# A change to a kernel

A Trainium2 kernel in Tile. Each change is traced through the code before it is run; then its result is given, and at the end why.

## The inputs

From the reference program:

~~~python
kernel_name = 'mk_conv_seq_d4_conv_nchw192_388dd7'
~~~

The reference program's inputs, by name, type and shape:

~~~text
x: float32 [4, 192, 64, 64]
L0_conv_ln_g: float32 [192]
L0_conv_ln_b: float32 [192]
L0_conv_m1_in_w: float32 [768, 192]
L0_conv_m1_conv_w: float32 [384, 4]
L0_conv_m1_conv_b: float32 [384]
L0_conv_m1_x_w: float32 [44, 384]
L0_conv_m1_dt_w: float32 [384, 12]
L0_conv_m1_dt_b: float32 [384]
L0_conv_m1_A_log: float32 [384, 16]
L0_conv_m1_D: float32 [384]
L0_conv_m1_out_w: float32 [192, 384]
L0_conv_m2_in_w: float32 [768, 192]
L0_conv_m2_conv_w: float32 [384, 4]
L0_conv_m2_conv_b: float32 [384]
L0_conv_m2_x_w: float32 [44, 384]
L0_conv_m2_dt_w: float32 [384, 12]
L0_conv_m2_dt_b: float32 [384]
L0_conv_m2_A_log: float32 [384, 16]
L0_conv_m2_D: float32 [384]
L0_conv_m2_out_w: float32 [192, 384]
L1_conv_ln1_g: float32 [192]
L1_conv_ln1_b: float32 [192]
L1_conv_in_proj_w: float32 [768, 192]
L1_conv_conv1d_w: float32 [384, 1, 3]
L1_conv_conv1d_b: float32 [384]
L1_conv_x_proj_w: float32 [44, 384]
L1_conv_dt_proj_w: float32 [384, 12]
L1_conv_dt_proj_b: float32 [384]
L1_conv_A_log: float32 [384, 16]
L1_conv_Dskip: float32 [384]
L1_conv_out_proj_w: float32 [192, 384]
L1_conv_dw_w: float32 [192, 1, 3, 3]
L1_conv_bn_g: float32 [192]
L1_conv_bn_b: float32 [192]
L1_conv_bn_mean: float32 [192]
L1_conv_bn_var: float32 [192]
L1_conv_ln2_g: float32 [192]
L1_conv_ln2_b: float32 [192]
L1_conv_mlp_w1: float32 [768, 192]
L1_conv_mlp_b1: float32 [768]
L1_conv_mlp_w2: float32 [192, 768]
L1_conv_mlp_b2: float32 [192]
L2_conv_w1: float32 [48, 192]
L2_conv_gamma: float32 [48]
L2_conv_beta: float32 [48]
L2_conv_running_mean: float32 [48]
L2_conv_running_var: float32 [48]
L2_conv_w2: float32 [1728, 48]
L2_conv_b2: float32 [1728]
L2_conv_bias: float32 [192]
L3_conv_norm1_g: float32 [192]
L3_conv_norm1_b: float32 [192]
L3_conv_w_sed: float32 [16, 192, 192]
L3_conv_proj_w: float32 [192, 192]
L3_conv_proj_b: float32 [192]
L3_conv_norm2_g: float32 [192]
L3_conv_norm2_b: float32 [192]
L3_conv_fc1_w: float32 [192, 768]
L3_conv_fc1_b: float32 [768]
L3_conv_fc2_w: float32 [768, 192]
L3_conv_fc2_b: float32 [192]
~~~

## The kernel

This version passes the check below. Parts that the changes do not touch are left out, as marked.

~~~python
# ... lines 1 to 5 stand in the diff
import concourse.tile as tile
from concourse import mybir
from concourse._compat import with_exitstack
from concourse.bass_utils import run_bass_kernel_spmd
from concourse.masks import make_identity
F32 = mybir.dt.float32
AF = mybir.ActivationFunctionType
ALU = mybir.AluOpType
AX = mybir.AxisListType
PSUM = bass.MemoryType.PSUM
DRAM = bass.MemoryType.DRAM
NB = 4
C = 192
CP = 96
HW = 64
L = HW * HW
DI = 384
ND = DI // 128
NS = 16
RK = 12
HID = 768
NH = HID // 128
T = 512
NT = L // T
NQ = 12
EPS = 1e-5
WIN = 4
# ... lines 33 to 45 stand in the diff
    def add(self, name, a):
        shape = a.shape[1:]
        n = int(np.prod(shape))
        assert a.shape[0] == self.parts
        self.at[name] = (self.width, shape)
        self.arrays.append(a.reshape(self.parts, n))
        self.width += n
    def array(self):
        return np.ascontiguousarray(np.concatenate(self.arrays, axis=1))
    def views(self, t):
        out = {}
        for name, (at, shape) in self.at.items():
            v = t[:, at : at + int(np.prod(shape))]
            if len(shape) == 2:
                v = v.rearrange("p (a b) -> p a b", a=shape[0])
            elif len(shape) == 3:
                v = v.rearrange("p (a b c) -> p a b c", a=shape[0], b=shape[1])
            out[name] = v
        return out
def chunked(a, p):
    a = a.reshape((a.shape[0] // p, p) + a.shape[1:])
    return np.moveaxis(a, 0, 1)
# ... lines 68 to 74 stand in the diff
            return x
        h = len(x) // 2
        return np.concatenate([conj(x[:h]), -x[h:]])
    def mult(a, b):
        n = len(a)
        if n == 1:
            return a * b
        h = n // 2
        a1, a2, b1, b2 = a[:h], a[h:], b[:h], b[h:]
        return np.concatenate(
            [mult(a1, b1) - mult(conj(b2), a2), mult(b2, a1) + mult(a2, conj(b1))]
# ... lines 86 to 91 stand in the diff
        self.ready = [0] * n
        self.now = 0
    def add(self, lane, gen):
        self.lanes[lane].append(gen)
    def tick(self):
        self.now += 1
        for n, lane in enumerate(self.lanes):
            if lane and self.now >= self.ready[n]:
                try:
                    self.ready[n] = self.now + next(lane[0])
                except StopIteration:
                    lane.popleft()
    def until(self, done):
        while not done():
            self.tick()
    def drain(self):
        self.until(lambda: not any(self.lanes))
class Piece:
    def __init__(self, pe=0.0, wait=0, after=(), burst=False, bank=False, lock=False):
        self.pe, self.wait, self.after, self.burst = pe, wait, after, burst
        self.bank, self.lock = bank, lock
class Behind:
    BANKS = 2
    def __init__(self, psum, tile, act, dve, lanes=4):
        self.psum, self.tile, self.act, self.dve = psum, tile, act, dve
        self.lanes = [deque() for _ in range(lanes)]
        self.says = [None] * lanes
        self.ready = [0] * lanes
        self.now, self.held, self.budget, self.pending = 0, 0, 0.0, []
        self.locked = False
    def add(self, lane, gen, said=None):
        self.lanes[lane].append((gen, said or Piece(1.7, bank=True)))
    def bank(self, shape, name):
        self.held += 1
        return self.psum.tile(shape, F32, name=name, tag="mm")
    def later(self, fn, dve=False, bank=True):
        done = [False]
        self.pending.append((self.now + (self.dve if dve else self.act), fn, done, bank))
        return done
    def issue(self, everything=False):
        keep = []
        for entry in self.pending:
# ... lines 134 to 138 left out
            else:
                keep.append(entry)
        self.pending = keep
    def try_lane(self, n, edge, force=False, idle=True):
        lane = self.lanes[n]
        if not lane:
            return None
        if self.says[n] is None:
            self.says[n] = lane[0][1]
            self.ready[n] = self.now + self.says[n].wait
# ... lines 149 to 153 left out
        if not force and (self.now < self.ready[n] or (p.burst and not edge)):
            return None
        self.locked |= p.lock
        try:
            said = next(lane[0][0])
            self.says[n] = said
            self.ready[n] = self.now + said.wait
        except StopIteration:
            lane.popleft()
            self.says[n] = None
        return p
    def tick(self, edge):
        self.now += 1
        self.issue()
        self.budget = min(self.budget + self.tile, self.tile)
        n = 0
        while n < len(self.lanes):
            p = self.try_lane(n, edge, idle=self.budget > 0)
            if p is None:
                n += 1
                continue
            self.budget -= p.pe
            if p.burst:
                edge = False
            if p.pe:
                n = 0
    def force(self, until):
        while not until():
            self.now += 1
            self.issue(True)
            if not any(self.try_lane(n, True, True) for n in range(len(self.lanes))):
                assert until() or self.pending, "stuck"
    def drain(self):
        self.force(lambda: not any(self.lanes) and not self.pending)
class NormT:
    FIRST = dict(pe=1.7, bank=True)
    def __init__(self, nc, const, work, behind):
        self.nc, self.work, self.behind = nc, work, behind
        self.mean_w = const.tile([CP, CP], F32, name="mean_w")
        nc.vector.memset(self.mean_w, 1.0 / C)
# ... lines 194 to 199 left out
    def run(self, x, g, b, d, which):
# ... lines 201 to 205 left out
        h = behind.later(
            lambda: nc.vector.tensor_tensor(
                d, x, mean.unsqueeze(1).broadcast_to([CP, 2, T]), ALU.subtract
# ... lines 209 to 211 left out
        yield Piece(after=[h], wait=3, lock=True)
        sq = self.work.tile([CP, 2, T], F32, name="ln_sq", bufs=1)
        nc.scalar.activation(sq, d, AF.Square)
        yield Piece(2.5, wait=2, bank=True)
        var = behind.bank([128, nq], "var")
        for q in range(nq):
            for k in range(2):
                nc.tensor.matmul(
                    var[:, q : q + 1],
                    sq[:, k, bass.ts(q, 128)],
# ... lines 222 to 226 left out
        rs = self.work.tile([128, nq], F32, name="ln_rs", tag=f"ln_rs{which}", bufs=1)
# ... lines 228 to 231 left out
        yield Piece(1.3, after=[h], wait=4, bank=True)
# ... lines 233 to 241 left out
        h = behind.later(
            lambda: nc.vector.tensor_tensor(
                d, d, rb.unsqueeze(1).broadcast_to([CP, 2, T]), ALU.mult
# ... lines 245 to 247 left out
        yield Piece(after=[h], wait=3)
        for k in range(2):
            nc.scalar.activation(
                d[:, k, :], d[:, k, :], AF.Identity, scale=g[:, k : k + 1], bias=b[:, k : k + 1]
            )
class MlpT:
    def __init__(self, nc, work, w1, b1, w2, behind):
        self.nc, self.work, self.w1, self.b1, self.w2 = nc, work, w1, b1, w2
        self.behind = behind
    def run(self, x, taken, last):
        nc, behind = self.nc, self.behind
        made = []
        for m in range(NH):
# ... lines 261 to 269 left out
            made.append(
# ... lines 271 to 277 left out
        yield Piece(after=made, burst=True)
        nc.scalar.activation(h, h, AF.Gelu)
        for k in range(2):
# ... lines 281 to 292 left out
            h_last = behind.later(lambda k=k, ps=ps: last(k, ps), dve=True)
        yield Piece(after=[h_last])
# ... lines 295 to 300 left out
class Mamba:
    def __init__(
        self, nc, name, taps, ins, const, work, psum_y, psum_a, dram, ident, ex, behind, shared=()
    ):
        self.behind, self.y_free, self.shared = behind, True, shared
        self.nc, self.name, self.taps, self.ex = nc, name, taps, ex
        self.work, self.psum_y, self.psum_a = work, psum_y, psum_a
        self.dram = dram
# ... lines 309 to 333 left out
    def front(self, xn, first, u):
        nc, K, behind = self.nc, self.taps, self.behind
        raw = self.work.tile([128, ND, K - 1 + T], F32, name="raw", bufs=1)
        if first:
            nc.gpsimd.memset(self.halo, 0.0)
        nc.gpsimd.tensor_copy(raw[:, :, 0 : K - 1], self.halo)
        def project(e, to):
            ps = behind.bank([128, T], "ps_in")
            for k in range(2):
                nc.tensor.matmul(
                    ps, self.in_w[:, k, bass.ts(e, 128)], xn[:, k, :], start=(k == 0), stop=(k == 1)
                )
            return behind.later(lambda: nc.scalar.copy(to, ps))
        made = []
        for d in range(ND):
            yield Piece(1.7, bank=True)
            made.append(project(d, raw[:, d, K - 1 :]))
        halves = []
        for d in range(ND):
            for j in range(K):
                if j % 2 == 0:
                    yield Piece(1.7 if j < K - 1 else 0.85, bank=j == 0, after=made + u["free"][:1])
# ... lines 356 to 370 left out
        yield Piece(after=halves, burst=True)
        nc.scalar.activation(xc, xc, AF.Silu)
        yield Piece(2.6, bank=True, wait=2)
        ps = behind.bank([RK + 2 * NS, T], "ps_x")
# ... lines 375 to 393 left out
        yield Piece(after=halves, burst=True)
# ... lines 395 to 402 left out
        yield Piece(1.7, bank=True, after=u["free"][1:])
        u["rows"] = rows
        z = u["z"] = self.work.tile([128, ND, T], F32, name="z", bufs=2)
        made = []
# ... lines 407 to 411 left out
        yield Piece(after=made, burst=True)
        nc.scalar.activation(z, z, AF.Silu)
        u["silu"] = True
    def load(self, u, pair, i):
        t = u["rows", pair, i] = self.work.tile([128, 4, T], F32, name=("dtE", "dtxE")[i], bufs=2)
        for j in range(4):
            row = 128 * (pair // 2) + 32 * j + 16 * (pair % 2)
# ... lines 419 to 421 left out
    def spread(self, u, o):
        B = u["B", o] = self.psum_a.tile([128, T], F32, name=f"B{o}", bufs=1)
# ... lines 424 to 430 left out
            v = self.work.tile([128, T], F32, name=f"{n}{o}", bufs=2 if n == "C" else 1)
# ... lines 432 to 436 left out
    def product(self, u, k):
        apart = k in self.shared
        if apart:
            h = self.work.tile([128, 4, T], F32, name="h_apart", bufs=2)
        else:
            h = self.work.tile([128, 4, T], F32, name="h", bufs=3)
        engine, B = (self.nc.gpsimd, "Bs") if apart else (self.nc.vector, "B")
        engine.tensor_tensor(
            h, u["rows", k // 2, 1], u[B, k % 2].unsqueeze(1).broadcast_to([128, 4, T]), ALU.mult
        )
        u["h", k] = h
# ... lines 448 to 462 left out
    def read(self, u, k):
# ... lines 464 to 471 left out
    def sum(self, u, k):
        i, h = k % 4, u.pop(("h", k))
        if i == 0:
            u["ys"] = self.psum_y.tile([128, T], F32, name="y")
        for j in range(4):
            self.nc.tensor.matmul(
                u["ys"][32 * j : 32 * j + 32, :],
                self.ex.gather[:, i // 2, :],
                h[:, j, :],
                start=(i == 0),
                stop=(i == 3 and not self.shared),
                skip_group_check=bool(self.shared),
            )
        if i == 3 and self.shared:
            c = k // 4
            self.nc.tensor.matmul(
                u["ys"],
                self.skip_w[:, c, :],
                u["xc"][:, c, :],
                start=False,
                stop=True,
                skip_group_check=True,
            )
# ... lines 495 to 508 left out
class Scans:
    AHEAD = 2
# ... lines 511 to 517 left out
    def at(self, i, fn):
        self.due.setdefault(i, []).append(fn)
    def tile(self, i):
        n, r = divmod(i, 4 * NQ)
        return self.units[n][0], self.units[n][1], r // 4, r % 4
    def run(self):
        n = len(self.units) * 4 * NQ
        m, u, _, _ = self.tile(0)
# ... lines 526 to 544 left out
    def step(self, i, n):
        m, u, k, j = self.tile(i)
        _, _, first, before, after = self.units[i // (4 * NQ)]
# ... lines 548 to 551 left out
        to = i + (12 if k % 2 else 8)
        if j == 0 and to < n:
            m2, u2, k2, _ = self.tile(to)
# ... lines 555 to 560 left out
        if j == 1 and k >= NQ - 2 and i + 8 < n:
            m2, u2, _, _ = self.tile(i + 8)
            m2.spread(u2, k - (NQ - 2))
            self.behind.budget -= 0.85
        if j == 2 and i + 6 < n:
            m2, u2, k2, _ = self.tile(i + 6)
# ... lines 567 to 569 left out
        if j == 3:
            self.behind.force(lambda: ("C", k % 2) in u)
            m.read(u, k)
            if k >= NQ - 2 and i + 8 < n:
                m2, u2, _, _ = self.tile(i + 8)
                self.behind.add(0, m2.spread_C(u2, k - (NQ - 2)), Piece(0.85, bank=True))
            if i + 1 < n:
                m2, u2, k2, _ = self.tile(i + 1)
# ... lines 578 to 597 left out
    def sum(self, m, u, k):
        m.sum(u, k)
        self.behind.budget -= 1.06
def two_mambas(tc, x, gb_ap, m_ins, ex_aps, out):
    nc = tc.nc
    nq = T // 128
    with ExitStack() as ctx:
        const = ctx.enter_context(tc.tile_pool(name="l0_const", bufs=1))
        work = ctx.enter_context(tc.tile_pool(name="l0_work", bufs=2))
        dram = ctx.enter_context(tc.tile_pool(name="l0_dram", bufs=3, space=DRAM))
        psum = ctx.enter_context(tc.tile_pool(name="l0_mm", bufs=2, space=PSUM))
        psum_y = ctx.enter_context(tc.tile_pool(name="l0_y", bufs=1, space=PSUM))
        psum_a = ctx.enter_context(tc.tile_pool(name="l0_a", bufs=1, space=PSUM))
# ... lines 611 to 628 left out
        def norm(u):
# ... lines 630 to 653 left out
            for k in range(2):
# ... lines 655 to 660 left out
                h = behind.later(
                    lambda k=k, ps=ps: nc.scalar.activation(
                        xT[:, k, :], ps, AF.Identity, scale=gb[:, k, 0:1], bias=gb[:, k, 1:2]
# ... lines 664 to 666 left out
            u["normed"][0] = True
        def front(u, i):
            yield from mambas[i].front(u["xT"], u["t"] == 0, u[i])
        def back(u):
            o = work.tile([128, nq, C], F32, name="o", bufs=2)
            made = []
            for q in range(nq):
                yield Piece(2.6, bank=True, wait=0 if q else 2)
                ps = behind.bank([128, C], "ps_out")
                for i in range(2):
                    for d in range(ND):
                        nc.tensor.matmul(
# ... lines 679 to 683 left out
                            skip_group_check=True,
                        )
                for k in range(2):
                    nc.tensor.matmul(
# ... lines 688 to 692 left out
                        skip_group_check=True,
                    )
                made.append(behind.later(lambda q=q, ps=ps: nc.scalar.copy(o[:, q, :], ps)))
            mambas[0].y_free = mambas[1].y_free = True
            yield Piece(after=made)
            u["added"][0] = True
            rows = out[u["b"], bass.ts(u["t"], T), :]
            nc.sync.dma_start(rows.rearrange("(q p) c -> p q c", p=128), o)
        units = [{"b": bi, "t": t, 0: {}, 1: {}, "added": [False], "normed": [False]} for bi in range(NB) for t in range(NT)]
        stream = []
        for n, u in enumerate(units):
            following = units[n + 1] if n + 1 < len(units) else None
            def before(i, n=n, u=u, following=following):
                if i == 0 and following:
                    load(following)
                    last = [units[n - 1]["added"]] if n else []
                    behind.add(3, norm(following), Piece(wait=3, after=last))
                if following:
                    behind.add(1, front(following, i), Piece(after=[following["normed"]]))
            for i in range(2):
                stream.append(
                    (
# ... lines 715 to 718 left out
                        (lambda u=u: behind.add(2, back(u), Piece())) if i else (lambda: None),
                    )
                )
        with tc.manual_schedule():
            load(units[0])
            behind.add(3, norm(units[0]), Piece())
            for i in range(2):
                behind.add(1, front(units[0], i), Piece(after=[units[0]["normed"]]))
            Scans(nc, stream, behind).run()
            behind.drain()
def mamba_block(tc, x, p96, p96_ap, p128, p128_ap, m_in, ex_aps, out, sums):
    nc = tc.nc
    with ExitStack() as ctx:
        const = ctx.enter_context(tc.tile_pool(name="l1_const", bufs=1))
        work = ctx.enter_context(tc.tile_pool(name="l1_work", bufs=2))
        dram = ctx.enter_context(tc.tile_pool(name="l1_dram", bufs=3, space=DRAM))
        psum = ctx.enter_context(tc.tile_pool(name="l1_mm", bufs=2, space=PSUM))
        psum_y = ctx.enter_context(tc.tile_pool(name="l1_y", bufs=1, space=PSUM))
        psum_a = ctx.enter_context(tc.tile_pool(name="l1_a", bufs=1, space=PSUM))
# ... lines 738 to 746 left out
        mamba = Mamba(
            nc, "m", 3, m_in, const, work, psum_y, psum_a, dram, ln.ident, ex, behind
# ... lines 749 to 754 left out
        nc.vector.tensor_tensor(bn_s, bn_s, w["bn_g"], ALU.mult)
        nc.vector.tensor_tensor(bn_t, bn_s, w["bn_mean"], ALU.mult)
        nc.vector.tensor_tensor(bn_t, w["bn_b"], bn_t, ALU.subtract)
# ... lines 758 to 771 left out
        def norm(u):
            xn = u["xn"] = work.tile([CP, 2, T], F32, name="xn", bufs=1)
            yield from ln.run(u["x"], w["ln1_g"], w["ln1_b"], xn, 1)
        def front(u):
            yield from mamba.front(u["xn"], u["t"] == 0, u["m"])
        def back(u):
# ... lines 778 to 780 left out
            inside = slice(1, HW + 1)
# ... lines 782 to 788 left out
            made = []
            for k in range(2):
# ... lines 791 to 800 left out
                made.append(
# ... lines 802 to 812 left out
            yield Piece(after=made)
# ... lines 814 to 818 left out
        def tail(b, t):
            s = strips[b, t]
            x2 = work.tile([CP, 2, T], F32, name="x2", bufs=2)
            made = []
            for k in range(2):
# ... lines 824 to 836 left out
                made.append(
                    behind.later(
                        lambda k=k, ps=ps: nc.scalar.activation(
# ... lines 840 to 842 left out
                            scale=bn_s[:, k : k + 1],
# ... lines 844 to 847 left out
            yield Piece(after=made, burst=True)
            nc.scalar.activation(x2, x2, AF.Gelu)
# ... lines 850 to 856 left out
            xn = work.tile([CP, 2, T], F32, name="xn2", tag="xn2", bufs=1)
            yield from ln.run(x2, w["ln2_g"], w["ln2_b"], xn, 2)
            units[b * NT + t]["past"][0] = True
            taken[0] = [False]
            behind.add(3, end(b, t, x2, xn, taken[0]), Piece(1.7, bank=True, wait=2))
        def end(b, t, x2, xn, taken):
            def last(k, ps):
# ... lines 864 to 872 left out
            yield from mlp.run(xn, taken, last)
# ... lines 874 to 883 left out
        for n, u in enumerate(units):
# ... lines 885 to 890 left out
        def after(n):
            u = units[n]
            b, t = u["b"], u["t"]
            behind.add(0, back(u), Piece(after=[units[n - 3]["past"]] if n > 2 else ()))
            first = [u["done"]] + ([units[n - 3]["ended"]] if n > 2 else [])
            for t2 in ([t - 1] if t else []) + ([t] if t == NT - 1 else []):
                behind.add(2, tail(b, t2), Piece(2.6, bank=True, after=first, wait=2))
        stream = [
            (mamba, u["m"], u["t"] == 0, lambda n=n: before(n), lambda n=n: after(n))
            for n, u in enumerate(units)
        ]
        with tc.manual_schedule():
            for u in units[:3]:
                load(u)
            behind.add(1, norm(units[0]))
            behind.add(1, front(units[0]), Piece())
            behind.add(1, norm(units[1]))
            Scans(nc, stream, behind).run()
            behind.drain()
def conv_and_windows(tc, x, sums, packs, aps, out):
    nc = tc.nc
    half, ALL = (slice(0, 64), slice(64, 128)), slice(0, 128)
    W = slice(0, NWIN)
    with ExitStack() as ctx:
        ctx.enter_context(tc.manual_schedule())
        const = ctx.enter_context(tc.tile_pool(name="l2_const", bufs=1))
# ... lines 917 to 923 stand in the diff
            return packs[name].views(t)
        w = pack("b48", nc.scalar) | pack("b96", nc.scalar) | pack("bv", nc.sync)
        def load(b, i2):
            img = work.tile([128, 3, WIN * WIN, 2, HW + 2], F32, name="img", bufs=1)
            nc.gpsimd.memset(img[:, :, :, :, 0 : HW + 2 : HW + 1], 0.0)
            if i2 == 0:
                nc.gpsimd.memset(img[:, 0:2, 0, 0, 1 : HW + 1], 0.0)
            for c, parts, ch, a in PIECES:
                rows = x[b, ch, :].rearrange("p (r i c) -> p r i c", i=WIN, c=HW)
                for v in range(2):
                    i = 2 * i2 + a - 1 + v
                    dst = img[parts, c, :, v, 1 : HW + 1]
                    if i < 0:
                        nc.sync.dma_start(dst[:, 1:, :], rows[:, :-1, WIN - 1, :])
                    else:
                        nc.sync.dma_start(dst, rows[:, :, i, :])
            return img
        def weights():
            eps = const.tile([128, 1], F32, name="eps")
            nc.vector.memset(eps, EPS)
            bn_s = const.tile([C // 4, 1], F32, name="bn_s")
            bn_t = const.tile([C // 4, 1], F32, name="bn_t")
            nc.scalar.activation(bn_s, w["var"], AF.Sqrt, bias=eps[: C // 4, :])
            nc.vector.reciprocal(bn_s, bn_s)
            nc.vector.tensor_tensor(bn_s, bn_s, w["gamma"], ALU.mult)
            nc.vector.tensor_tensor(bn_t, bn_s, w["mean"], ALU.mult)
            nc.vector.tensor_tensor(bn_t, w["beta"], bn_t, ALU.subtract)
# ... lines 951 to 955 left out
            ps = bank("ps_se")[: C // 4, 0, :NB]
# ... lines 957 to 960 left out
            se = const.tile([C // 4, NB], F32, name="se")
            nc.scalar.activation(se, ps, AF.Relu, scale=bn_s, bias=bn_t)
            wt = const.tile([128, 3, 4, NB], F32, name="wt")
            w2 = work.tile([C // 4, 4, 3, 128], F32, name="w2", tag="hid", bufs=1)
            nc.scalar.dma_start(w2, aps["se_w2"])
            ps = bank("ps_wt")[:, 0, : 3 * 4 * NB].rearrange("p (c j b) -> p c j b", c=3, j=4)
            for c in range(3):
                for j in range(4):
                    nc.tensor.matmul(
                        ps[:, c, j, :], w2[:, j, c, :], se, start=True, stop=True
                    )
            nc.vector.tensor_tensor(
                wt, ps, w["b2"].unsqueeze(3).broadcast_to([128, 3, 4, NB]), ALU.add
            )
            return eps, wt
        def bank(name):
            return psum.tile([128, 2, T], F32, name=name, tag="mm")
# ... lines 978 to 1017 stand in the diff
            nc.scalar.activation(rs, var[:, :, W], AF.Sqrt, bias=eps)
            nc.vector.reciprocal(rs, rs)
# ... lines 1020 to 1037 stand in the diff
                        at = j + tap % 3
                        src = img[:, c, :, tap // 3, at : at + HW - 3 : WIN]
                        wk = wt[:, c, tap, b : b + 1]
                        if tap == 3:
# ... lines 1042 to 1143 stand in the diff
                    for s, p, cols in sides:
                        nc.tensor.matmul(
                            ps[p], w["fc2_w"][:, m, cols], h[:, m, s, :], start=(m == 0), stop=(m == NH - 1)
                        )
                nc.vector.scalar_tensor_tensor(
                    o[:, c, :, j::WIN],
                    ps.rearrange("p (r c) -> p r c", c=HW // WIN),
                    w["fc2_b"][:, c : c + 1],
                    x3[:, c, :].rearrange("p (r c) -> p r c", c=HW // WIN),
# ... lines 1153 to 1177 stand in the diff
    dram = ctx.enter_context(tc.tile_pool(name="images", bufs=1, space=DRAM))
    x1 = dram.tile([NB, L * C], F32, name="x1")
    x2 = dram.tile([NB, C, L], F32, name="x2")
    keep = ctx.enter_context(tc.tile_pool(name="keep", bufs=1))
    sums = keep.tile([CP, 2, NB * NT], F32, name="sums")
    def m_ins(name):
        return packs[name], aps[name], aps[f"{name}_in_w"], aps[f"{name}_dt_w"]
    two_mambas(
        tc,
        aps["x"],
        aps["ln_gb"],
        [m_ins("m1"), m_ins("m2")],
        (aps["spread"], aps["gather"]),
        x1.rearrange("b (t c) -> b t c", c=C),
    )
    mamba_block(
# ... lines 1194 to 1196 left out
        aps["a96"],
        packs["a128"],
        aps["a128"],
        m_ins("m"),
        (aps["spread"], aps["gather"]),
# ... lines 1202 to 1204 left out
    conv_and_windows(tc, x2, sums, packs, aps, out)
def scan_order(a):
    a = a.reshape(ND, 4, 2, 16, 2, 8)
    return a.transpose(3, 5, 0, 2, 4, 1).reshape(128, NQ, 4)
def scan_matrices():
    spread = np.zeros((RK + 2 * NS, 4, 16, 8), np.float32)
# ... lines 1211 to 1213 left out
    gather = np.zeros((16, 8, 2, 2, 16), np.float32)
# ... lines 1215 to 1217 left out
    return spread.reshape(RK + 2 * NS, 4, 128), gather.reshape(128, 2, 32)
def laid_out(inputs):
    arrays, packs = {}, {}
    def mamba(name, in_w, conv_w, conv_b, x_w, dt_w, dt_b, A_log, D, out_w):
# ... lines 1222 to 1230 left out
        ):
            p.add(n, a if n == "A_log" else chunked(a, 128))
        arrays[f"{name}_in_w"] = chunked(in_w.T, CP)
        arrays[f"{name}_dt_w"] = dt_w.T
# ... lines 1235 to 1240 left out
    arrays["x"] = inputs["x"].reshape(NB, L, C)
    ln = np.stack([inputs["L0_conv_ln_g"], inputs["L0_conv_ln_b"]], axis=1)
    arrays["ln_gb"] = chunked(ln, CP)
    i = {k[len("L1_conv_") :]: v for k, v in inputs.items() if k.startswith("L1_conv_")}
    mamba(
        "m",
        i["in_proj_w"],
        i["conv1d_w"].reshape(DI, -1),
# ... lines 1249 to 1257 left out
    for n in ("ln1_g", "ln1_b", "bn_g", "bn_b", "bn_mean", "bn_var", "ln2_g", "ln2_b"):
        p.add(n, chunked(i[n], CP))
    p.add("dw", chunked(i["dw_w"].reshape(C, 9), CP))
    p.add("w1", chunked(i["mlp_w1"].T, CP))
    p.add("b2", chunked(i["mlp_b2"], CP))
    p = packs["a128"] = Pack(128)
    p.add("b1", chunked(i["mlp_b1"], 128))
    p.add("w2", chunked(i["mlp_w2"].T, 128))
    i = {k[len("L2_conv_") :]: v for k, v in inputs.items() if k.startswith("L2_conv_")}
    i |= {k[len("L3_conv_") :]: v for k, v in inputs.items() if k.startswith("L3_conv_")}
    p = packs["b48"] = Pack(C // 4)
    for n, k in (
        ("gamma", "gamma"),
        ("beta", "beta"),
        ("mean", "running_mean"),
        ("var", "running_var"),
    ):
        p.add(n, i[k].reshape(C // 4, 1))
    arrays["se_w2"] = paired(i["w2"].reshape(C, 9, C // 4)[:, :4]).transpose(3, 2, 1, 0)
    p = packs["b96"] = Pack(CP)
    p.add("w1", chunked(i["w1"].T, CP))
    p = packs["bv"] = Pack(128)
    p.add("b2", paired(i["b2"].reshape(C, 9)[:, :4]))
    for n in ("bias", "norm1_g", "norm1_b", "proj_b", "norm2_g", "norm2_b", "fc2_b"):
# ... lines 1282 to 1297 stand in the diff
    return {n: np.ascontiguousarray(a) for n, a in arrays.items()}, packs
def kernel(**inputs):
    inputs = {k: np.asarray(v) for k, v in inputs.items()}
    arrays, packs = laid_out(inputs)
    nc = bacc.Bacc("TRN2", target_bir_lowering=False, num_devices=1)
    aps, feeds = {}, {}
    for n, a in arrays.items():
        feeds[f"in_{n}"] = a
        aps[n] = nc.dram_tensor(
            f"in_{n}", a.shape, mybir.dt.from_np(a.dtype), kind="ExternalInput"
        ).ap()
    out = nc.dram_tensor("out_0", (NB, C, HW, HW), F32, kind="ExternalOutput").ap()
    with tile.TileContext(nc) as tc:
        program(tc, aps, packs, out)
    r = run_bass_kernel_spmd(nc, [feeds], core_ids=[0])
    return r.results[0]["out_0"]
~~~

## The check

Each version is built for the chip and then run in the instruction-level simulator with its race detector on. The run must end, and the outputs must be finite and agree with the reference within bounds. A version can fail by a data race, a semaphore race, a deadlock, NaN or inf, wrong values, a read of memory that it has not written, or a refusal by the build. The simulator fills memory that was never written with NaN and refuses most reads of bytes that still belong to an earlier tile. Tile gives a tile its slot at its first write; tiles of one tag take their slots in the order in which the code first writes them, while other ready work may be reordered; a deadlock over slots is found when the kernel is built.

## Change 1, to the kernel above

~~~diff
--- before.py
+++ after.py
@@ -1,5 +1,6 @@
 from collections import deque
 from contextlib import ExitStack
+from itertools import zip_longest
 import numpy as np
 import concourse.bacc as bacc
 import concourse.bass as bass
@@ -33,13 +34,16 @@
 NPOS = WIN * WIN
 NWIN = L // NPOS
 NP = NPOS // 2
-AHEAD = 2
+FENCE = 4
+XW, X3 = 3, 3
 PIECES = (
     (0, slice(0, 128), slice(0, 128), 0),
     (1, slice(0, 64), slice(128, 192), 0),
-    (1, slice(64, 128), slice(0, 64), 1),
-    (2, slice(0, 128), slice(64, 192), 1),
+    (1, slice(64, 128), slice(128, 192), 1),
+    (2, slice(0, 128), slice(0, 128), 1),
 )
+X_SIGNS = "--+-++-+-+----++"
+W_SIGNS = "------------+-+-"
 class Pack:
     def __init__(self, parts):
         self.parts, self.arrays, self.at, self.width = parts, [], {}, 0
@@ -68,7 +72,7 @@
 def position(g, a):
     return 8 * (g // WIN) + WIN * a + g % WIN
 def paired(a):
-    return np.moveaxis(np.concatenate([a, a]).reshape((3, 128) + a.shape[1:]), 0, 1)
+    return np.stack([a[:128], np.concatenate([a[128:], a[128:]]), a[:128]], axis=1)
 def sedenion_signs():
     def conj(x):
         if len(x) == 1:
@@ -86,6 +90,15 @@
         )
     eye = np.eye(16)
     return [[int(mult(eye[i], eye[i ^ k])[k]) for k in range(16)] for i in range(16)]
+def near_convolution():
+    sign = sedenion_signs()
+    a, b = ([1 if v == "+" else -1 for v in text] for text in (X_SIGNS, W_SIGNS))
+    s, rest = [], []
+    for k in range(16):
+        row = [sign[i][k] * a[i] * b[i ^ k] for i in range(16)]
+        s.append(1 if sum(row) >= 0 else -1)
+        rest.append([i for i in range(16) if row[i] != s[k]])
+    return a, b, s, rest
 class Lanes:
     def __init__(self, n):
         self.lanes = [deque() for _ in range(n)]
@@ -917,7 +930,7 @@
         work = ctx.enter_context(tc.tile_pool(name="l2_work", bufs=2))
         dram = ctx.enter_context(tc.tile_pool(name="l2_dram", bufs=NP, space=DRAM))
         psum = ctx.enter_context(tc.tile_pool(name="l2_mm", bufs=2, space=PSUM))
-        psum_s = ctx.enter_context(tc.tile_pool(name="l2_sed", bufs=4, space=PSUM))
+        psum_s = ctx.enter_context(tc.tile_pool(name="l2_sed", bufs=2, space=PSUM))
         def pack(name, engine):
             t = const.tile([packs[name].parts, packs[name].width], F32, name=f"t_{name}")
             engine.dma_start(t, aps[name])
@@ -978,40 +991,55 @@
         first = load(0, 0)
         eps, wt = weights()
         w |= pack("bw", nc.scalar)
-        sed = []
-        for g in range(NP):
-            sed.append(const.tile([128, 3, 2 * C], F32, name=f"sed{g}"))
-            nc.scalar.dma_start(sed[g], aps["sed"][g])
+        sed = const.tile([128, 2, 16, C], F32, name="sed")
+        for i in range(2):
+            nc.scalar.dma_start(sed[:, i], aps["sed"][:, i])
         ones = const.tile([128, 1, 128], F32, name="ones")
         nc.vector.memset(ones, 1.0 / C)
-        ones = ones.broadcast_to([128, 3, 128])
-        turned = const.tile([128, 2], F32, name="turned")
-        for i, n in enumerate(("norm1_g", "norm1_b")):
-            for p, sign in zip(half, (1.0, -1.0)):
-                nc.vector.tensor_scalar_mul(turned[p, i : i + 1], w[n][p, 1:2], sign)
-        lanes = Lanes(4)
-        signs = sedenion_signs()
+        ones = ones.broadcast_to([128, 2, 128])
+        x_sign, w_sign, y_sign, rest = near_convolution()
+        flip = const.tile([128, 1], F32, name="flip")
+        twice = const.tile([128, 2], F32, name="twice")
+        for p, v in zip(half, (1.0, -1.0)):
+            nc.vector.memset(flip[p, :], v)
+            for i in range(2):
+                nc.vector.memset(twice[p, i : i + 1], v * (2.0 - 4.0 * i))
+        norm1 = {}
+        for g in range(NP):
+            key = x_sign[position(g, 0)], x_sign[position(g, 1)]
+            if key not in norm1:
+                norm1[key] = const.tile([128, 2, 3], F32, name=f"norm1_{len(norm1)}")
+                for i, n in enumerate(("norm1_g", "norm1_b")):
+                    for c, p, _, a in PIECES:
+                        nc.vector.tensor_scalar_mul(
+                            norm1[key][p, i, c : c + 1], w[n][p, c : c + 1], float(key[a])
+                        )
+        xh = const.tile([128, NP + 2, 3, NWIN], F32, name="xh")
+        at = list(range(NP))
+        spare = deque(range(NP, NP + 2))
+        w_main = const.tile([128, 16, C], F32, name="w_main")
+        w_side = const.tile([128, NP, C], F32, name="w_side")
+        lanes = Lanes(5)
         def each(outs, wt, v, cols):
             for start in (True, False):
                 for k in range(2):
                     c, p = (2 * k, ALL) if start else (1, half[k])
                     nc.tensor.matmul(
-                        outs[k], wt[p, c, cols[k]], v[p, c, :], start=start, stop=not start
+                        outs[k], wt[p, c % 2, cols[k]], v[p, c, :], start=start, stop=not start
                     )
         def full(ps):
             return [ps[:, k, W] for k in range(2)]
         def affine(o, v, g, b):
             nc.scalar.activation(o, v, AF.Identity, scale=g, bias=b)
-        def normed(v, which):
+        def normed(v, which, sq):
             mean = bank("mean")
             each(full(mean), ones, v, [ALL, ALL])
             d = work.tile([128, 3, NWIN], F32, name=f"d{which}", bufs=1)
             nc.vector.tensor_tensor(d[:, 0::2, :], v[:, 0::2, :], mean[:, :, W], ALU.subtract)
             for k, p in enumerate(half):
                 nc.vector.tensor_tensor(d[p, 1, :], v[p, 1, :], mean[p, k, W], ALU.subtract)
-            sq = work.tile([128, 3, NWIN], F32, name=f"sq{which}", bufs=1)
             nc.scalar.activation(sq, d, AF.Square)
-            yield 5
+            yield 3
             var = bank("var")
             each(full(var), ones, sq, [ALL, ALL])
             rs = work.tile([128, 2, NWIN], F32, name="rs", bufs=2)
@@ -1020,18 +1048,19 @@
             nc.gpsimd.tensor_tensor(d[:, 0::2, :], d[:, 0::2, :], rs, ALU.mult)
             for k, p in enumerate(half):
                 nc.gpsimd.tensor_tensor(d[p, 1, :], d[p, 1, :], rs[p, k, :], ALU.mult)
-            yield 12
+            yield 6
             return d
-        xw, xn, stored, outs = {}, {}, {}, {}
-        added, ready, closed = set(), set(), set()
+        xn, kept, stored, outs = {}, {}, {}, {}
+        read, ready, projected, through, closed = set(), set(), set(), set(), set()
+        turned, back = set(), set()
         def prepare(b):
             for g in range(NP):
                 i2, j = divmod(g, WIN)
                 if j == 0:
                     img = first if b == i2 == 0 else load(b, i2)
-                while b and g >= AHEAD and (b - 1, g - AHEAD) not in added:
+                while g >= XW and (b, g - XW) not in read:
                     yield 1
-                v = xw[b, g] = work.tile([128, 3, NWIN], F32, name="xw", bufs=NP + AHEAD)
+                v = work.tile([128, 3, NWIN], F32, name="xw", bufs=XW)
                 for c in range(3):
                     for tap in (3, 0, 1, 2):
                         o = v[:, c, :].rearrange("p (r c) -> p r c", c=HW // WIN)
@@ -1042,102 +1071,210 @@
                             affine(o, src, wk, w["bias"][:, c : c + 1])
                         else:
                             nc.vector.scalar_tensor_tensor(o, src, wk, o, ALU.mult, ALU.add)
-                        yield 2
-                lanes.add(3, first_norm(b, g))
-        def first_norm(b, g):
-            d = yield from normed(xw[b, g], 1)
+                        yield 1
+                kept[b, g] = dram.tile([128, 3, NWIN], F32, name="kept", bufs=2 * NP)
+                nc.sync.dma_start(kept[b, g], v)
+                lanes.add(3, first_norm(b, g, v))
+        def first_norm(b, g, v):
+            sq = work.tile([128, 3, NWIN], F32, name="sq", bufs=1)
+            d = yield from normed(v, 1, sq)
+            read.add((b, g))
             if b == 0:
-                t = xn[b, g] = work.tile([128, 4, NWIN], F32, name="xn", bufs=NP)
+                t = xn[b, g] = work.tile([128, 3, NWIN], F32, name="xn", bufs=NP)
             else:
-                t = work.tile([128, 4, NWIN], F32, name="xo", bufs=1)
+                t = sq
+            n = norm1[x_sign[position(g, 0)], x_sign[position(g, 1)]]
             for c in range(3):
-                affine(t[:, c, :], d[:, c, :], w["norm1_g"][:, c : c + 1], w["norm1_b"][:, c : c + 1])
-            affine(t[:, 3, :], d[:, 1, :], turned[:, 0:1], turned[:, 1:2])
+                affine(t[:, c, :], d[:, c, :], n[:, 0, c : c + 1], n[:, 1, c : c + 1])
             if b:
-                stored[b, g] = dram.tile([128, 4, NWIN], F32, name="ahead")
+                stored[b, g] = dram.tile([128, 3, NWIN], F32, name="ahead", bufs=NP)
                 nc.sync.dma_start(stored[b, g], t)
             ready.add((b, g))
         def fetch(b):
             for g in range(NP):
-                t = xn[b, g] = work.tile([128, 4, NWIN], F32, name="xn", bufs=NP)
+                t = xn[b, g] = work.tile([128, 3, NWIN], F32, name="xn", bufs=NP)
                 nc.sync.dma_start(t, stored.pop((b, g)))
-        def terms(k, side):
-            out, at = [], position(k, side)
-            for i in range(NP):
-                s = [signs[position(i, a)][at] for a in range(2)]
-                out += [(i, 0, 0, s[0]), (i, 1, 1 if s[0] == s[1] else 3, s[0]), (i, 2, 2, s[1])]
-            return sorted(out, key=lambda t: -t[3])
+        def butterfly(engine, s, d, a, b):
+            engine.tensor_tensor(s, a, b, ALU.add)
+            engine.tensor_tensor(d, a, b, ALU.subtract)
+        def walsh_weights():
+            for j in range(16):
+                if w_sign[j] > 0:
+                    nc.scalar.activation(sed[:, :, j, :], sed[:, :, j, :], AF.Copy, scale=-1.0)
+            def split(v, bit):
+                return v.rearrange("p (h e l) -> p e h l", e=2, l=bit * C)
+            one, two = (xh[:, 4 * i : 4 * i + 4].rearrange("p a b c -> p (a b c)") for i in range(2))
+            for i in range(2):
+                src = sed[:, i].rearrange("p j c -> p (j c)")
+                for bit, dst in ((8, one), (2, two), (1, one), (4, w_main.rearrange("p j c -> p (j c)"))):
+                    a = split(src, bit)
+                    for e, op in enumerate((ALU.add, ALU.subtract)):
+                        p, o = ALL, split(dst, bit)[:, e]
+                        if i and bit == 4:
+                            p, o = half[e], w_side[half[e]].rearrange("p (h l) c -> p h (l c)", h=2)
+                        nc.gpsimd.tensor_tensor(o, a[p, 0], a[p, 1], op)
+                        yield 1
+                    src = dst
+            turned.add("weights")
+        def both(v, to):
+            swapped = work.tile([128, NWIN], F32, name="swapped", bufs=2)
+            for k in range(2):
+                nc.scalar.copy(swapped[half[k], :], v[half[1 - k], 1, :])
+            butterfly(nc.vector, to[:, 0, :], to[:, 2, :], v[:, 0, :], v[:, 2, :])
+            nc.vector.scalar_tensor_tensor(
+                to[:, 1, :], v[:, 1, :], flip, swapped, ALU.mult, ALU.add
+            )
+        def across():
+            n = 0
+            for bit in (4, 2, 1):
+                for a in range(NP):
+                    if a & bit:
+                        continue
+                    s, d = at[a], at[a | bit]
+                    to = spare.popleft()
+                    engine = nc.gpsimd if n % 3 == 1 else nc.vector
+                    butterfly(engine, xh[:, to], xh[:, d], xh[:, s], xh[:, d])
+                    at[a] = to
+                    spare.append(s)
+                    n += 1
+                    yield 1
+        def forward(b):
+            for g in range(NP):
+                both(xn[b, g], xh[:, at[g]])
+                yield 1
+            yield from across()
+            turned.add(b)
+        def inverse(b):
+            yield from across()
+            for g in range(NP):
+                to, old = spare.popleft(), at[g]
+                both(xh[:, old], xh[:, to])
+                at[g] = to
+                spare.append(old)
+                back.add((b, g))
+                yield 1
+        def parts():
+            ps = psum_s.tile([128, 2, T], F32, name="sed_ps")
+            ends = [ps[:, k, W] for k in range(2)]
+            sides = [ps[half[k], k, NWIN:] for k in range(2)]
+            return ps, ends, sides
+        main, side = slice(0, 128), slice(128, C)
+        def spectrum(g):
+            v = xh[:, at[g]]
+            ps, ends, sides = parts()
+            for outs, cols in ((ends, main), (sides, side)):
+                for start in (True, False):
+                    for k in range(2):
+                        if start:
+                            wt, x = w_main[:, position(g, k), cols], v[:, 2 * k, :]
+                        else:
+                            wt, x = w_side[half[k], g, cols], v[half[k], 1, :]
+                        nc.tensor.matmul(outs[k], wt, x, start=start, stop=not start)
+                    lanes.tick()
+            for k in (1, 0):
+                nc.scalar.activation(v[half[k], 1, :], sides[k], AF.Copy, scale=-1.0 / 32)
+            nc.scalar.activation(v[:, 0::2, :], ps[:, :, W], AF.Copy, scale=-1.0 / 32)
+        def slots(k):
+            n = [rest[position(k, s)] for s in range(2)]
+            t = [[[i for i in n[s] if i // WIN % 2 == p] for p in range(2)] for s in range(2)]
+            def beside(a, b, last):
+                for i, j in zip_longest(a, b):
+                    yield [(s, v, last) for s, v in ((0, i), (1, j)) if v is not None]
+            first, second = list(beside(t[0][0], t[1][1], True)), list(beside(t[0][1], t[1][0], True))
+            alone = [[(s, i, False)] for s in range(2) for i in n[s]]
+            alone.insert(1, alone.pop(len(n[0])))
+            together = list(beside(n[0], n[1], False))
+            return alone[:2] + first + alone[2:] + second, together[:1] + first + together[1:] + second
         def product(b, k):
             y = work.tile([128, 3, NWIN], F32, name="y", bufs=2)
-            for m, sides in enumerate(
-                (
-                    [(0, ALL, slice(0, 128))],
-                    [(0, half[0], slice(128, 192)), (1, half[1], slice(192, 256))],
-                    [(1, ALL, slice(256, 384))],
-                )
-            ):
-                ps = psum_s.tile([128, 2, NWIN], F32, name="sed_ps")
-                made = [terms(k, side) for side, _, _ in sides]
-                for n in range(3 * NP):
-                    for t, (_, parts, cols) in zip(made, sides):
-                        i, c, data, sign = t[n]
+            ps, ends, sides = parts()
+            for outs, cols, made in zip((ends, sides), (main, side), slots(k)):
+                left = [sum(s == t[0] for slot in made for t in slot) for s in range(2)]
+                begun = [False, False]
+                alone = [t for slot in made for t in slot if t[0] == 1 and not t[2]]
+                fences = (alone[0], alone[-1]) if cols == side else ()
+                for slot in made:
+                    for s, i, last in slot:
+                        g, a = i // (2 * WIN) * WIN + i % WIN, i // WIN % 2
+                        p, c = (half[a], 1) if last else (ALL, 2 * a)
+                        left[s] -= 1
+                        wt, x, o = sed[p, int(last), i ^ position(k, s)], xn[b, g][p, c, :], outs[s]
+                        n = NWIN
+                        if (s, i, last) in fences:
+                            n -= FENCE
+                            nc.tensor.matmul(
+                                ps[:, 1, NWIN + n :], wt[:, 64:], x[:, n:], start=not begun[s], stop=False,
+                                skip_group_check=True,
+                            )
+                            begun[s] = True
                         nc.tensor.matmul(
-                            ps[parts, int(sign < 0), :],
-                            sed[i ^ k][:, c, cols],
-                            xn[b, i][:, data, :],
-                            start=(n == 0 or t[n - 1][3] != sign),
-                            stop=(n == 3 * NP - 1 or t[n + 1][3] != sign),
+                            o[:, :n], wt[:, cols], x[:, :n], start=not begun[s], stop=left[s] == 0,
+                            skip_group_check=bool(fences),
                         )
+                        begun[s] = True
                     lanes.tick()
-                neg = work.tile([128, NWIN], F32, name="neg", bufs=2)
-                nc.scalar.copy(neg, ps[:, 1, :])
-                nc.vector.tensor_tensor(y[:, m, :], ps[:, 0, :], neg, ALU.subtract)
+            lanes.until(lambda: (b, k) in back)
+            v = xh[:, at[k]]
+            for s in (1, 0):
+                nc.vector.tensor_tensor(y[half[s], 1, :], sides[s], v[half[s], 1, :], ALU.add)
+            nc.vector.tensor_tensor(y[:, 0::2, :], ps[:, :, W], v[:, 0::2, :], ALU.add)
             return y
-        def project(b, k, y):
-            yield 3
-            nc.scalar.activation(y, y, AF.Gelu)
-            yield 3
+        def signed_gelu(k, y):
+            s = [y_sign[position(k, a)] for a in range(2)]
+            if s[0] == s[1]:
+                nc.scalar.activation(y, y, AF.Gelu, scale=2.0 * s[0])
+                return
+            for a in range(2):
+                nc.scalar.activation(y[:, 2 * a, :], y[:, 2 * a, :], AF.Gelu, scale=2.0 * s[a])
+            i = int(s[0] < 0)
+            nc.scalar.activation(y[:, 1, :], y[:, 1, :], AF.Gelu, scale=twice[:, i : i + 1])
+        def project(b, k, y, x3):
+            n = b * NP + k
+            yield 2
+            signed_gelu(k, y)
+            yield 2
             ps = bank("ps_proj")
-            x3 = work.tile([128, 3, NWIN], F32, name="x3", bufs=2)
             ends = full(ps)
-            each(ends, w["proj_w"], y, [slice(0, 128), slice(64, 192)])
+            each(ends, w["proj_w"], y, [main] * 2)
             middle = [ps[p, s, NWIN:] for s, p in enumerate(half)]
-            each(middle, w["proj_w"], y, [slice(128, 192), slice(0, 64)])
-            v = xw.pop((b, k))
+            each(middle, w["proj_w"], y, [side] * 2)
             for o, c, p in (
+                (middle[1], 1, half[1]),
                 (middle[0], 1, half[0]),
-                (middle[1], 1, half[1]),
                 (ends[0], 0, ALL),
                 (ends[1], 2, ALL),
             ):
                 nc.vector.scalar_tensor_tensor(
-                    x3[p, c, :], o, w["proj_b"][p, c : c + 1], v[p, c, :], ALU.add, ALU.add
-                )
-            added.add((b, k))
-            yield 5
-            d = yield from normed(x3, 2)
+                    x3[p, c, :], o, w["proj_b"][p, c : c + 1], x3[p, c, :], ALU.add, ALU.add
+                )
+            projected.add(n)
+            yield 3
+            while n > 1 and n - 2 not in through:
+                yield 1
             xn2 = work.tile([128, 3, NWIN], F32, name="xn2", bufs=2)
+            d = yield from normed(x3, 2, xn2)
             for c in range(3):
                 affine(xn2[:, c, :], d[:, c, :], w["norm2_g"][:, c : c + 1], w["norm2_b"][:, c : c + 1])
             lanes.add(1, mlp(b, k, x3, xn2))
         def mlp(b, k, x3, xn2):
             i2, j = divmod(k, WIN)
-            yield 3
+            yield 2
             h = work.tile([128, NH, 2, NWIN], F32, name="hid", bufs=1)
             for m in range(NH):
                 ps = bank("ps_h")
                 each(full(ps), w["fc1_w"], xn2, [bass.ts(m, 128)] * 2)
                 affine(h[:, m], ps[:, :, W], 1.0, w["fc1_b"][:, m : m + 1])
-                yield 3
+                yield 2
+            through.add(b * NP + k)
             nc.scalar.activation(h, h, AF.Gelu)
-            yield 5
+            yield 3
             if j == 0:
                 outs[b, i2] = work.tile([128, 3, HW // WIN, HW], F32, name="o", bufs=1)
             o = outs[b, i2]
             for c, sides in (
-                (0, [(0, ALL, slice(0, 128))]),
-                (2, [(1, ALL, slice(64, 192))]),
-                (1, [(0, half[0], slice(128, 192)), (1, half[1], slice(0, 64))]),
+                (0, [(0, ALL, main)]),
+                (2, [(1, ALL, main)]),
+                (1, [(0, half[0], side), (1, half[1], side)]),
             ):
                 ps = bank("ps_o")[:, 0, W]
                 for m in range(NH):
@@ -1153,25 +1290,32 @@
                     ALU.add,
                     ALU.add,
                 )
-                yield 6
+                yield 2
             if j == WIN - 1:
                 for c, p, ch, a in PIECES:
                     rows = out[b, ch, :, :].rearrange("p (r i) c -> p r i c", i=WIN)
                     nc.sync.dma_start(rows[:, :, 2 * i2 + a, :], o[p, c])
-            closed.add((b, k))
+            closed.add(b * NP + k)
+        lanes.add(4, walsh_weights())
         lanes.add(2, prepare(0))
-        lanes.until(lambda: (0, NP - 1) in ready)
         for b in range(NB):
+            lanes.until(lambda: (b, NP - 1) in ready and "weights" in turned)
             if b:
-                lanes.until(lambda: (b, NP - 1) in ready)
                 fetch(b)
-                lanes.until(lambda: (b - 1, NP - 1) in added and not lanes.lanes[0])
+            lanes.add(4, forward(b))
+            lanes.until(lambda: b in turned)
             if b + 1 < NB:
                 lanes.add(2, prepare(b + 1))
+            for g in range(NP):
+                spectrum(g)
+            lanes.add(4, inverse(b))
             for k in range(NP):
-                if k > 1:
-                    lanes.until(lambda: (b, k - 2) in closed)
-                lanes.add(0, project(b, k, product(b, k)))
+                n = b * NP + k
+                lanes.until(lambda: n < 2 or n - 2 in projected)
+                lanes.until(lambda: n < X3 or n - X3 in closed)
+                x3 = work.tile([128, 3, NWIN], F32, name="x3", bufs=X3)
+                nc.sync.dma_start(x3, kept.pop((b, k)))
+                lanes.add(0, project(b, k, product(b, k), x3))
         lanes.drain()
 @with_exitstack
 def program(ctx, tc, aps, packs, out):
@@ -1282,16 +1426,10 @@
         p.add(n, paired(i[n]))
     p.add("fc1_b", chunked(i["fc1_b"], 128))
     p = packs["bw"] = Pack(128)
-    p.add("proj_w", paired(i["proj_w"]))
-    p.add("fc1_w", paired(i["fc1_w"]))
+    p.add("proj_w", paired(i["proj_w"])[:, :2])
+    p.add("fc1_w", paired(i["fc1_w"])[:, :2])
     p.add("fc2_w", chunked(i["fc2_w"], 128))
-    w_sed = i["w_sed"]
-    arrays["sed"] = np.stack(
-        [
-            chunked(np.block([[w_sed[position(g, a ^ e)] for e in range(2)] for a in range(2)]), 128)
-            for g in range(NP)
-        ]
-    )
+    arrays["sed"] = paired(np.moveaxis(i["w_sed"], 0, 1))[:, :2]
     arrays["spread"], arrays["gather"] = scan_matrices()
     for n, p in packs.items():
         arrays[n] = p.array()
~~~

### Trace

1. Hunks in order.
- Imports and constants add `zip_longest`, `FENCE`, `XW, X3` and sign strings. `PIECES` gets new channel ranges.
- `paired` changes layout, and `near_convolution` is new.
- `l2_sed` goes from 4 to 2 bufs.
- `sed` becomes one tile. New const tiles are `flip`, `twice`, `norm1_*`, `xh`, `w_main` and `w_side`. There are 5 lanes.
- `normed` takes `sq`. `prepare` spills `kept` to DRAM.
- Walsh transforms, `spectrum`, a rewritten `product`, `project`/`mlp` gates and the main loop follow, then the host arrays.

2. Layout. `paired` now gives chunk 0 = channels 0-127, chunk 1 = 128-191 twice, chunk 2 = 0-127. `PIECES` agrees: chunk 1 upper half and chunk 2 belong to a=1. `each` reads `wt[p, c % 2, cols[k]]`, so c=2 takes chunk 0, and `proj_w`/`fc1_w` are cut with `[:, :2]`. Outputs use `main` for the ends and `side` for the halves, and biases follow `paired`. The `se_w2` shape remains [48,4,3,128]. Consistent.

3. Does the sign algebra hold? The wanted result is y_k = sum sign·x_i·w_(i^k). With x' = a·x and w' = b·w it equals s_k(conv − 2·rest). `if w_sign[j] > 0` with `scale=-1.0` makes sed = −w'. The spectrum is multiplied by −1/32, and the unnormalised inverse gives (−1/32)·16·(−conv) = conv/2. The direct matmuls add −rest. Gelu's `scale=2.0 * s` restores s(conv − 2·rest). For mixed signs, `twice` column 0 is (+2, −2) and column 1 is (−2, +2); `i = int(s[0] < 0)` picks the right one.

4. Walsh axes. `position` puts g bit 4 on 8, a on 4, and low g bits on 2 and 1. Weights use bits 8, 2, 1, 4; data use `both` for a and `across` for g. In `both`, chunk 1 lower = v+swapped and upper = −v+swapped = lower−upper, matching sum then difference. Scratch: `one` = 4·3·256 = 3072 = 16·192 elements, likewise `two`. The sources go sed, one, two, one, then w_main: never an in-place transform. For i=1, bit 4, `a[p, 0]` is [64,2,768] and `w_side` as `p h (l c)` is [64,2,768]. All 128 partitions of w_side are covered by e=0,1.

5. Slots of `xh`. Initially at=[0..7], spare=[8,9]. First trip of bit 4, a=0: s=0, d=4, to=8; add goes to 8, then slot 4 = slot0 − slot4, then spare=[9,0]. The addition reads slot 4 before it is overwritten, and the difference still sees slot 0. Next a=1 takes 9 and frees 1; a=2 takes 0, already read. At the inverse's end each g moves to a spare and frees its old one, so a slot awaiting `product` is never in `spare`. Unwritten slots 8 and 9 are written before any read. The weight scratch is finished before forward(0), through `"weights" in turned`.

6. PSUM space. `l2_mm` has 2 tiles of 4 KiB = 4 banks. `l2_sed` has 2 tiles [128,2,512] fp32 = 4 banks. Total 8, exactly full. In `spectrum`, ends[k] is bank k columns 0-255 and sides[k] bank k columns 256-511. The sides group opens after the ends group closed; its start clears bits, not data, as the Trainium skill's PSUM page states.

7. Do the fences lose a partial sum? In the side pass `together[:1]` gives s=0, then s=1. For the s=1 fence n=252: a full-width matmul starts at bank 1 columns 508-511, clearing all four quadrants. Then `o[:, :252]` with start=False finds clear bits and overwrites. Weight columns 64:192 put columns 128-191 on partitions 64-127, the ones read. Later matmuls cover 256 columns and accumulate everywhere. The last fence splits its columns without overlap. Junk in partitions 0-63, columns 508-511, is outside both `ps[:, :, W]` and `sides[1]`.

8. Row tiles. The PSUM page warns of different row tiles in one bank. `first` has s0 on rows 0-63 and s1 on rows 64-127, in banks 0 and 1. `second` swaps. Full-row matmuls in `alone[2:]` or `together[1:]` stand between. This needs non-trivial `rest`. For k=0 the row gives eight plus signs and eight minus signs: rest = 1,3,6,8,10,11,13,14. In `slots`, lists of unequal length leave slots with only one entry from `zip_longest`. Other k were not expanded; an empty list would break `alone[0]`. That remains a small risk.

9. Start flags in the main pass: `alone.insert(1, alone.pop(len(n[0])))` gives s0 then s1 as first terms, each start=True in its own bank. `left` counts all terms, so stop falls on the last.

10. Tile lifetimes.
- `xw`, 3: trip g=3 waits for (b,0) in `read`, after the norm. The `kept` DMA was already emitted.
- `kept`, 16: eight of b plus eight of b+1; those of b are popped before prepare(b+2).
- `ahead`, 8: fetched before prepare(b+1).
- `y`, 2: n−2 in `projected`.
- `x3`, 3: n−3 in `closed`.
- `xn2`, 2: n−2 in `through`, added after the last fc1 read.
- `sq`, `d1`, `d2`, `hid`, `o`: each serial on one lane.
- `mm` banks are read before each yield.

Each releasing access is emitted before the next owner's first write, so no slot cycle appears. Product's wait on `back` depends only on lane 4, which uses no `l2_sed` tile.

11. SBUF sum in bytes.
- Const: sed 24576, xh 30720, w_main 12288, w_side 6144, bw 12288 = 86016.
- Work: img 25344, xw 9216, sq 3072, d1+d2 6144, rs 4096, xn 24576, swapped 2048, y 6144, x3 9216, xn2 6144, hid 12288, o 12288 = 120576.
- Together 206592. Small tiles (ones 512, b96 384, sums 256, wt 192, bv about 160, and some dozen of 32) add about 2000: near 208600 of about 212800. It fits, by about 4 KiB. Lines 951-955 are left out and may hold small tiles.

12. Operand legality. GpSimd butterflies touch SBUF only. The vector adds have one PSUM input. `swapped` is a ScalarE copy between partition starts 0 and 64 of 64 rows. `x3` is updated in place element by element after its DMA from `kept`, which Tile orders as a DRAM tile.

13. Weighing. No printed line yields a fault. The riskiest new access is the fence's start in bank 1, closed by `begun[s] = True` before the remaining 252 columns and by ends[1] being complete. Residual risks are the thin space margin and the unexpanded `rest` lists. The forecast is that the version should pass.

Verdict before the run: it passes the check (chance of passing: 82 in 100).

### Result

The version failed with a data race.

~~~text
PsumBankConflict: PSUM bank conflict (core 0): PE WRITE(sed_ps_46541) and the earlier PE WRITE(sed_ps_46541) both use PSUM bank 6, partitions 0-31, and nothing orders them: the earlier instruction is PE instruction #12272 and engine PE is only synchronized with PE instructions through #12245. PSUM collision: two Tensor Engine matmuls from different row tiles (stationary operands at SBUF partitions 0 and 64, tiling mode 64x64) write the same PSUM bank quadrant (partitions 0-63 and 0-63) without ordering. The PE array runs different row tiles of one tiling mode concurrently; on trn2 this is NRT error 1004 (PSUM_COLLISION) at 4 or more fp32 columns per matmul and silently wrong sums at 1-2 columns.
Prior Instruction I-46630 :  PE Matmult out=[dt.float32@sed_ps_46541_set+256:[[1024, 64], [1, 256]]] in=[dt.float32@xn_45570_set+256:[[768, 64], [1, 256]], dt.float32@sed_45175_set+4736:[[6144, 64], [1, 64]]] start_tensor_calc=False stop_tensor_calc=False tile_size=(64, 64) tile_position=(0, 0) 
Current Instruction I-46642 :  PE Matmult out=[dt.float32@sed_ps_46541_set+256:[[1024, 64], [1, 256]]] in=[dt.float32@xn_45284_set+49408:[[768, 64], [1, 256]], dt.float32@sed_45175_set+397760:[[6144, 64], [1, 64]]] start_tensor_calc=False stop_tensor_calc=False tile_size=(64, 64) tile_position=(64, 0) 
~~~

## Trying a fix

Two matmuls of one `sed_ps` tile write bank 6 in mode 64x64 from row tiles 0 and 64; the PE is synchronized only through #12245, before #12272. The weight offsets 4736 and 397760 = 64·6144 + 4544 name chunk 1, entries 8 and 7, columns 128. Expanding `rest` gives [4, 11, 12, 13] for k = 3, side 0: i = 11 comes in `first`, i = 4 in `second`, both into `sides[0]`. Step 8 accepted the full-row matmuls between them as order; the checker does not take them, with the last `FENCE`, as order. The new `slots`/`product` set it off. A repair can make PE wait for a completion between opposite row tiles. Main and side passes share the pattern, so the wait goes where a bank's row half changes.

~~~diff
--- before.py
+++ after.py
@@ -1186,6 +1186,13 @@
             together = list(beside(n[0], n[1], False))
             return alone[:2] + first + alone[2:] + second, together[:1] + first + together[1:] + second
+        token = const.tile([128, FENCE], F32, name="token")
+        def settle():
+            ps = bank("ps_token")[:, 0, :FENCE]
+            nc.tensor.matmul(ps, ones[:, 0, :], ones[:, 0, :FENCE], start=True, stop=True)
+            nc.vector.tensor_copy(token, ps)
+            nc.tensor.matmul(ps, ones[:, 0, :], ones[:, 0, :FENCE], start=True, stop=True)
         def product(b, k):
             y = work.tile([128, 3, NWIN], F32, name="y", bufs=2)
+            rows = [None, None]
             ps, ends, sides = parts()
             for outs, cols, made in zip((ends, sides), (main, side), slots(k)):
@@ -1198,4 +1205,9 @@
                         g, a = i // (2 * WIN) * WIN + i % WIN, i // WIN % 2
                         p, c = (half[a], 1) if last else (ALL, 2 * a)
+                        if last:
+                            if rows[s] == 1 - a:
+                                settle()
+                                rows = [None, None]
+                            rows[s] = a
                         left[s] -= 1
                         wt, x, o = sed[p, int(last), i ^ position(k, s)], xn[b, g][p, c, :], outs[s]
~~~

In `settle` the VectorE copy waits for a matmul queued after the earlier row tile, and the second matmul, overwriting what the copy reads, waits for that copy. PE thus observes completion past the earlier row tile before the opposite one starts, in both passes. The helper uses an `mm` slot whose earlier users have emitted their reads, and adds 16 bytes per partition before padding. The SBUF total stays thin, and later faults may have been hidden. Chance of passing: 77 in 100.

The patched version passed the check.

The pass confirms that a completion wait between opposite row halves is enough for the check; the patched version was not run on a chip. `settle()` makes PE wait for a VectorE copy, so the patch cures the reported pair and keeps the rest of the change. The waits in the main pass and on entering the side pass were not tested alone.

## Why change 1 failed

The rule stands in the Trainium skill's PSUM page: different row tiles may not access one PSUM bank at the same time, and software must synchronize them. No run on a chip is shown, so whether the full-row matmuls between them keep the two apart there is left open. Before the change, `product` read all 128 rows in every matmul, `xn[b, i][:, data, :]`, so no two row tiles arose there.

The trace in hindsight. Step 8 went wrong. It named the right hazard, then closed it by saying that full-row matmuls "stand between". It named no wait that orders the two row tiles.

The printed code held a clue. `FENCE` splits off a matmul with `wt[:, 64:]`, 128 columns wide, in the side pass only, which suggests that 64-column full-row matmuls were not thought enough there. Step 7 checked the fences only for lost sums and never asked what they order. Expanding `rest` for k = 3 gives [1, 2, 7, 10] on side 1, so the last fence, at i = 10, lies between the two matmuls of the message, in the other bank. The checker did not take it as order either.

Step 8 also turned its doubt to empty lists, and step 13 then ranked the fence's start flag as the riskiest access. Its sentence that no printed line yields a fault is false: the printed `slots` and `product` yield this one. The sums of step 11 recount correctly.

To carry over. When matmuls from different row tiles of one tiling mode, here K=64 from SBUF partitions 0 and 64, write one PSUM bank and quadrant, do not take full-row matmuls issued between them as ordering; look for a completion wait or an explicit drain between them, or separate banks per row tile.
